# A change to a kernel

A Trainium2 kernel in Tile for eight cores. Each change is traced through the code before it is run; then its result is given, and at the end why.

## The inputs

From the reference program:

~~~python
kernel_name = 'mk_seq_preln_d1_jaxref_r4_e9ffb5'
~~~

The reference program's inputs, by name, type and shape, before any split over the cores:

~~~text
L0_attn_x: bfloat16 [2, 2048, 256]
L0_attn_Wq: bfloat16 [256, 256]
L0_attn_bq: bfloat16 [256]
L0_attn_Wk: bfloat16 [256, 256]
L0_attn_bk: bfloat16 [256]
L0_attn_Wv: bfloat16 [256, 256]
L0_attn_bv: bfloat16 [256]
L0_attn_Wo: bfloat16 [256, 256]
L0_attn_bo: bfloat16 [256]
L0_attn_decay_params: bfloat16 [16, 2]
L0_attn_mix_weights: bfloat16 [16, 2]
L0_ffn_W1: bfloat16 [1024, 256]
L0_ffn_b1: bfloat16 [1024]
L0_ffn_W2: bfloat16 [256, 1024]
L0_ffn_b2: bfloat16 [256]
~~~

## The kernel

This version passes the check below. Parts that the changes do not touch are left out, as marked.

~~~python
from concourse import mybir, bass
F = mybir.dt.float32
B = mybir.dt.bfloat16
A = mybir.AluOpType
AF = mybir.ActivationFunctionType
AX = mybir.AxisListType
ET = mybir.EngineType
PSUM = bass.MemoryType.PSUM
SHIFT = 50.0
EPS = 1e-5
SAFE_COUNT = 1024
def input_shard_spec():
    g = ("core_b", "hbm")
    return {
        "L0_attn_Wq": (g, None), "L0_attn_Wk": (g, None), "L0_attn_Wv": (g, None),
        "L0_attn_bq": (g,), "L0_attn_bk": (g,),
        "L0_attn_decay_params": (g, None), "L0_attn_mix_weights": (g, None),
    }
def kernel(tc, ins, outs):
    nc = tc.nc
    out = outs[0]
    x = ins["L0_attn_x"]
    G = [list(range(8))]
    pools = []
    def pool(**kw):
        p = tc.tile_pool(**kw)
        pools.append(p)
        return p.__enter__()
    cst = pool(name="cst", bufs=1)
# ... lines 30 to 34 left out
    def misc(shape, dt=F, name="m"):
        return mpool.tile(shape, dt, name=name, tag="misc")
# ... lines 37 to 39 left out
        def matmul(*a, **k):
            nmm[0] += 1
            return nc.tensor.matmul(*a, **k)
        @staticmethod
        def transpose(*a, **k):
            nmm[0] += 1
            return nc.tensor.transpose(*a, **k)
    pid = nc.sync.partition_id()
    bat = (pid >> 2).with_bounds(min_val=0, max_val=1)
    xb = [cst.tile([128, 4, 256], B, name=f"xb{i}") for i in range(4)]
    xv = x.rearrange("b (n t p) c -> (b n) p t c", n=4, t=4, p=128)
    def load_x(i):
        nc.sync.dma_start(out=xb[i][:], in_=xv[bass.ds(bat * 4 + i, 1)].rearrange("o p t c -> (o p) t c"))
    def vec(name):
        return ins["L0_" + name].rearrange("(o c) -> o c", o=1)
    small = cst.tile([128, 144], B, name="small")
    brow = small[:, 0:128].rearrange("p (a c) -> p a c", a=2)
    pf = small[:, 128:144].rearrange("p (k h n) -> p k h n", k=2, h=4)
    wqkv = cst.tile([64, 3, 256], B, name="wqkv")
# ... lines 59 to 64 left out
    nc.scalar.preload_act_table_set("natural_log_exp_and_others")
    nc.gpsimd.dma_start(out=brow[:, 1, :], in_=vec("attn_bk").broadcast_to([128, 64]))
    nc.gpsimd.dma_start(out=brow[:, 0, :], in_=vec("attn_bq").broadcast_to([128, 64]))
    nc.gpsimd.dma_start(out=wqkv[:, 2, :], in_=ins["L0_attn_Wv"][:, :])
    for i in range(1, 4):
        load_x(i)
    wo_ld = cst.tile([128, 2, 256], B, name="wo_ld")
    nc.sync.dma_start(out=wo_ld[:], in_=ins["L0_attn_Wo"].rearrange("(a p) c -> p a c", p=128))
    w1_ld = cst.tile([128, 8, 256], B, name="w1_ld")
    nc.sync.dma_start(out=w1_ld[:], in_=ins["L0_ffn_W1"].rearrange("(a p) c -> p a c", p=128))
    w2_ld = cst.tile([128, 2, 1024], B, name="w2_ld")
    nc.sync.dma_start(out=w2_ld[:], in_=ins["L0_ffn_W2"].rearrange("(a p) c -> p a c", p=128))
    borow = cst.tile([1, 256], B, name="borow")
    bvrow = cst.tile([1, 16, 16], B, name="bvrow")
    b1row = cst.tile([8, 128], B, name="b1row")
    b2row = cst.tile([1, 256], B, name="b2row")
    nc.sync.dma_start(out=borow[:], in_=vec("attn_bo"))
    nc.sync.dma_start(out=bvrow[:].rearrange("p a b -> p (a b)"), in_=vec("attn_bv"))
    nc.sync.dma_start(out=b1row[:], in_=ins["L0_ffn_b1"].rearrange("(k p) -> k p", p=128))
    nc.sync.dma_start(out=b2row[:], in_=vec("ffn_b2"))
    xres = cst.tile([128, 4, 256], B, name="xres")
# ... lines 86 to 90 left out
    ident = cst.tile([128, 128], B, name="ident")
    onesb = cst.tile([128, 512], B, name="onesb")
    epst = cst.tile([128, 1], F, name="epst")
    tio = cst.tile([128, 512], F, name="tio")
    tir = cst.tile([128, 512], F, name="tir")
    dio = cst.tile([128, 128], F, name="dio")
    dab = cst.tile([128, 128], F, name="dab")
    vaug = cst.tile([128, 16, 4, 32], B, name="vaug")
    nc.vector.memset(onesb[:], 1.0)
    nc.vector.memset(epst[:], EPS)
    nhalf = cst.tile([128, 1], F, name="nhalf")
    nc.gpsimd.memset(nhalf[:], -0.5)
    nc.gpsimd.affine_select(out=ident[:], in_=onesb[:, 0:128], pattern=[[-1, 128]], compare_op=A.is_equal,
                            fill=0.0, base=0, channel_multiplier=1)
    nc.gpsimd.iota(dio[:], pattern=[[1, 128]], base=0, channel_multiplier=-1, allow_small_or_imprecise_dtypes=True)
    nc.gpsimd.iota(tio[:], pattern=[[1, 512]], base=0, channel_multiplier=0, allow_small_or_imprecise_dtypes=True)
    nc.gpsimd.iota(tir[:], pattern=[[-1, 512]], base=512, channel_multiplier=0, allow_small_or_imprecise_dtypes=True)
    nc.vector.memset(vaug[:, :, :, 16:32], 1.0)
    qraw = [cst.tile([128, 512], B, name=f"qraw{i}") for i in range(4)]
    qup = [cst.tile([128, 512], B, name=f"qup{i}") for i in range(4)]
    qdn = [cst.tile([128, 512], B, name=f"qdn{i}") for i in range(4)]
    qdg = [cst.tile([128, 4, 512], B, name=f"qdg{i}") for i in range(4)]
    kraw = [cst.tile([128, 512], B, name=f"kraw{i}") for i in range(4)]
    k1a = [cst.tile([128, 512], B, name=f"k1a{i}") for i in range(4)]
    k1b = [cst.tile([128, 512], B, name=f"k1b{i}") for i in range(4)]
    xnT = [cst.tile([128, 2, 512], B, name=f"xnT{i}") for i in range(4)]
    ka = {}
    kb = {}
    wT = cst.tile([128, 2, 2, 4, 2, 16], B, name="wT")
    wvT = cst.tile([128, 2, 64], B, name="wvT")
    UP = cst.tile([128, 512], B, name="UP")
    DN = cst.tile([128, 512], B, name="DN")
    C = cst.tile([128, 2], F, name="C")
    mask = cst.tile([128, 4, 128], F, name="mask")
    woT = cst.tile([128, 4, 256], B, name="woT")
    w1T = cst.tile([128, 2, 1024], B, name="w1T")
    w2T = cst.tile([128, 8, 256], B, name="w2T")
    xrb = cst.tile([128, 4, 256], F, name="xrb")
    b2b = cst.tile([128, 256], F, name="b2b")
    b1c = cst.tile([128, 8], F, name="b1c")
    bsel8 = cst.tile([8, 8, 128], B, name="bsel8")
    lnst = [cst.tile([128, 4, 6], F, name=f"lnst{i}") for i in range(4)]
    lnmv = cst.tile([128, 4, 4, 2], F, name="lnmv")
    lnrs = cst.tile([128, 4, 4], F, name="lnrs")
    xn = [cst.tile([128, 4, 256], B, name=f"xn{i}") for i in range(4)]
    def bn(i, ts):
        for t in ts:
            nc.vector.bn_stats(lnst[i][:, t, :], xb[i][:, t, :])
    def aggr(i, ts):
        for t in ts:
            nc.vector.bn_aggr(lnmv[:, i, t, :], lnst[i][:, t, :])
    def stats(i):
        bn(i, range(4))
        aggr(i, range(4))
    def rstd(i, lo=0, hi=4):
        nc.scalar.activation(lnrs[:, i, lo:hi], lnmv[:, i, lo:hi, 1], AF.Ln, bias=epst[:])
        nc.scalar.activation(lnrs[:, i, lo:hi], lnrs[:, i, lo:hi], AF.Exp, scale=-0.5)
    def norm(i, ts=range(4), eng=None):
        for t in ts:
            (eng or nc.vector).tensor_scalar(xn[i][:, t, :], xb[i][:, t, :], lnmv[:, i, t, 0:1],
                                             lnrs[:, i, t:t + 1], A.subtract, A.mult)
    pcol = cst.tile([128, 8], F, name="pcol")
    mix4, qbc, kbc = pcol[:, 4:5], pcol[:, 2:3], pcol[:, 3:4]
    tails = {}
    def prep_start():
        V = nc.vector
        pr = cst.tile([128, 2, 4, 2], F, name="pr")
        dpc = cst.tile([128, 4, 2], F, name="dpc")
        mxx = cst.tile([128, 4, 1], F, name="mxx")
        mex = cst.tile([128, 4, 2], F, name="mex")
        eex = cst.tile([128, 4, 2], F, name="eex")
        msum = cst.tile([128, 4, 1], F, name="msum")
        sel8 = cst.tile([128, 8], F, name="sel8")
        sel64 = cst.tile([128, 4, 16], F, name="sel64")
        psel = cst.tile([128, 2, 8], F, name="psel")
        bsel = cst.tile([128, 2, 64], F, name="bsel")
        V.tensor_scalar(dpc[:], pf[:, 0], 0.01, 0.9999, A.max, A.min)
        nc.scalar.activation(pr[:, 0], dpc[:], AF.Ln)
        V.tensor_tensor(mxx[:], pf[:, 1, :, 0:1], pf[:, 1, :, 1:2], A.max)
        V.tensor_tensor(mex[:], pf[:, 1], mxx[:].broadcast_to([128, 4, 2]), A.subtract)
        nc.scalar.activation(eex[:], mex[:], AF.Exp)
        V.tensor_reduce(sel8[:], ident[:].rearrange("p (k d) -> p k d", d=16), AX.X, A.add)
        V.tensor_tensor(msum[:], eex[:, :, 0:1], eex[:, :, 1:2], A.add)
        nc.scalar.activation(msum[:], msum[:], AF.Ln)
        idv = ident[:].rearrange("p (h n d) -> p h n d", h=4, n=2)
        V.tensor_tensor(sel64[:], idv[:, :, 0, :], idv[:, :, 1, :], A.add)
        V.tensor_tensor(pr[:, 1], mex[:], msum[:].broadcast_to([128, 4, 2]), A.subtract)
        prv = pr[:].rearrange("p k h n -> p k (h n)")
        V.tensor_tensor(psel[:], prv, sel8[:].unsqueeze(1).broadcast_to([128, 2, 8]), A.mult)
        V.tensor_reduce(pcol[:, 0:2], psel[:], AX.X, A.add)
        lncol = pcol[:, 0:1]
        nc.scalar.activation(UP[:], tio[:], AF.Exp, scale=lncol)
        V.scalar_tensor_tensor(dab[:], dio[:], -1.0, dio[:], A.mult, A.max)
        mk8 = cst.tile([128, 4, 2, 128], F, name="mk8")
        tails["mk8"] = mk8
        prk = [pr[:, k, 0:3].unsqueeze(3).broadcast_to([128, 3, 2, 128]) for k in range(2)]
        nc.gpsimd.tensor_tensor(mk8[:, 0:3], dab[:].unsqueeze(1).unsqueeze(1).broadcast_to([128, 3, 2, 128]), prk[0],
                                A.mult)
        nc.gpsimd.tensor_tensor(mk8[:, 0:3], mk8[:, 0:3], prk[1], A.add)
        wm = opool.tile([128, 512], F, name="wm", tag="ops")
        wps = spool.tile([128, 3, 512], F, name="wps", tag="S")
        wpb = wps[:, 0, :].bitcast(B)
        for _ in range(8):
            warm(wm)
        for i in (1, 0, 2):
            for e in range(2):
                o = (i * 2 + e) * 64
                PE.transpose(wpb[:, o:o + 64], wqkv[:, i, e * 128:e * 128 + 128], ident[0:64, 0:64])
        for _ in range(5):
            warm(wm)
        bn(0, (0, 1))
        aggr(0, (0, 1))
        rstd(0, 0, 2)
        bn(0, (2, 3))
        aggr(0, (2, 3))
        nc.scalar.activation(DN[:], tir[:], AF.Exp, scale=lncol)
        rstd(0, 2, 4)
        nc.scalar.activation(mix4, pcol[:, 1:2], AF.Exp, bias=-1.3862943611198906)
        src = wpb[:, 0:256].rearrange("p (a h d) -> p a h d", a=4, h=4)
        wTv = wT[:].rearrange("p a b h n d -> p (a b) h n d")
        for n in range(2):
            V.tensor_copy(wTv[:, :, :, n, :], src)
        norm(0)
        ps = spool.tile([128, 3, 512], F, name="ps0", tag="S")
        tp, kp = ps[:, 0, :].bitcast(B), ps[:, 2, :]
        tq = wps[:, 2, :].bitcast(B)
        qp = misc([128, 512], name="qp")[:]
        for t in range(4):
            for e, d in ((0, tp), (1, tq)):
                PE.transpose(d[:, t * 128:t * 128 + 128], xn[0][:, t, e * 128:e * 128 + 128], ident[:])
        V.tensor_tensor(bsel[:], brow, sel64[:].rearrange("p h d -> p (h d)").unsqueeze(1).broadcast_to(
            [128, 2, 64]), A.mult)
        V.tensor_copy(xnT[0][:, 0, :], tp[:, 0:512])
        nc.scalar.activation(xnT[0][:, 1, :], tq[:, 0:512], AF.Copy)
        V.tensor_reduce(pcol[:, 2:4], bsel[:], AX.X, A.add)
        V.tensor_copy(wvT[:].rearrange("p a b -> p (a b)"), wpb[:, 256:384])
        for kind, pp in ((1, kp), (0, qp)):
            for e in range(2):
                PE.matmul(pp, lhsT=wT[:, kind, e].rearrange("p h n d -> p (h n d)"),
                          rhs=xnT[0][:, e, :], start=(e == 0), stop=(e == 1))
        nc.scalar.activation(mk8[:, 0:3], mk8[:, 0:3], AF.Exp)
        for n in range(2):
            nc.scalar.activation(mk8[:, 3, n], dab[:], AF.Exp, scale=pr[:, 0, 3, n:n + 1],
                                 bias=pr[:, 1, 3, n:n + 1])
        bn(1, (0, 1))
        V.tensor_tensor(mask[:, 0:3], mk8[:, 0:3, 0, :], mk8[:, 0:3, 1, :], A.add)
        V.tensor_scalar(kraw[0][:], kp, kbc, mix4, A.add, A.mult)
        nc.scalar.activation(qraw[0][:], qp, AF.Identity, bias=qbc)
        diag_k(0, V, (0,))
        diag_q(0, V, (0,))
        nc.gpsimd.tensor_tensor(mask[:, 3:4], mk8[:, 3:4, 0, :], mk8[:, 3:4, 1, :], A.add)
        bn(1, (2, 3))
        def pre1():
            diag_k(0, V, (1,))
            diag_q(0, V, (1,))
            aggr(1, range(4))
        def pre2():
            diag_q(0, V, (2,))
        def pre3():
            diag_q(0, V, (3,))
        def pre4():
            V.tensor_tensor(qdn[0][:], qraw[0][:], DN[:], A.mult)
            nc.scalar.activation(C[:, 0:1], lncol, AF.Exp, scale=512.0)
            nc.scalar.activation(C[:, 1:2], lncol, AF.Exp, scale=1024.0)
        return {1: pre1, 2: pre2, 3: pre3, 4: pre4}
    def warm(ps, n=512):
        PE.matmul(ps[:, 0:n], lhsT=onesb[:, 0:128], rhs=onesb[:, 0:n], start=True, stop=True)
    def diag_k(i, eng, which=(0, 1)):
        kv4 = kraw[i][:].rearrange("p (a c) -> p a c", a=4)
        if 0 in which:
            eng.tensor_tensor(k1a[i][:].rearrange("p (a c) -> p a c", a=4), kv4,
                              DN[:, 384:512].unsqueeze(1).broadcast_to([128, 4, 128]), A.mult)
        if 1 in which:
            eng.tensor_tensor(k1b[i][:].rearrange("p (a c) -> p a c", a=4), kv4,
                              UP[:, 0:128].unsqueeze(1).broadcast_to([128, 4, 128]), A.mult)
    def diag_q(i, eng, cs=range(4)):
        for c in cs:
            if c < 3:
                eng.tensor_tensor(qdg[i][:, c, 128 * (c + 1):512], qraw[i][:, 128 * (c + 1):512],
                                  UP[:, 0:128 * (3 - c)], A.mult)
            if c > 0:
                eng.tensor_tensor(qdg[i][:, c, 0:128 * c], qraw[i][:, 0:128 * c],
                                  DN[:, 512 - 128 * c:512], A.mult)
    def kver(i, a, m):
        d = ka if a else kb
        if (i, 0) not in d:
            t = cst.tile([128, 512], B, name=f"k{'a' if a else 'b'}{i}_0")
            nc.vector.tensor_tensor(t[:], kraw[i][:], DN[:] if a else UP[:], A.mult)
            d[i, 0] = t
        if (i, m) not in d:
            t = cst.tile([128, 512], B, name=f"k{'a' if a else 'b'}{i}_{m}")
            nc.vector.tensor_scalar(t[:], d[i, 0][:], C[:, m - 1:m], None, A.mult)
            d[i, m] = t
    def vproj(i):
        vp = misc([128, 4, 64], name="vp")
        for t in range(4):
            for e in range(2):
                PE.matmul(vp[:, t, :], lhsT=xnT[i][:, e, t * 128:t * 128 + 128], rhs=wvT[:, e, :],
                                 start=(e == 0), stop=(e == 1))
        return nc.vector.tensor_copy(vaug[:, 4 * i:4 * i + 4, :, 0:16], vp[:].rearrange("p t (h d) -> p t h d", h=4))
    def prep_k(i):
        tp = misc([128, 512], name="tp")[:].bitcast(B)
        for e in range(2):
            for t in range(4):
                o = e * 512 + t * 128
                PE.transpose(tp[:, o:o + 128], xn[i][:, t, e * 128:e * 128 + 128], ident[:])
            if e == 0:
                yield
        nc.vector.tensor_copy(xnT[i][:, 0, :], tp[:, 0:512])
        nc.vector.tensor_copy(xnT[i][:, 1, :], tp[:, 512:1024])
        yield
        pp = misc([128, 512], name="pp")[:]
        for e in range(2):
            PE.matmul(pp, lhsT=wT[:, 1, e].rearrange("p h n d -> p (h n d)"), rhs=xnT[i][:, e, :],
                             start=(e == 0), stop=(e == 1))
            if e == 0:
                yield
        nc.vector.tensor_scalar(kraw[i][:], pp, kbc, mix4, A.add, A.mult)
        kver(i, False, i - 1)
        yield
        late[0] = vproj(i)
        yield
    def prep_q(i):
        pp = misc([128, 512], name="pq")[:]
        for e in range(2):
            PE.matmul(pp, lhsT=wT[:, 0, e].rearrange("p h n d -> p (h n d)"), rhs=xnT[i][:, e, :],
                             start=(e == 0), stop=(e == 1))
            if e == 0:
                yield
        nc.vector.tensor_scalar(qraw[i][:], pp, qbc, None, A.add)
        nc.vector.tensor_tensor(qup[i][:], qraw[i][:], UP[:], A.mult)
        if i < 3:
            nc.vector.tensor_tensor(qdn[i][:], qraw[i][:], DN[:], A.mult)
        diag_k(i, nc.gpsimd)
        diag_q(i, nc.gpsimd)
        with tc.issue_after(anchor[0].ins):
            for X in range(i):
                kver(X, True, i - X - 1)
            for X in range(i + 1, 4):
                kver(X, False, X - i - 1)
        yield
    quant = {}
    asum = {}
    thrs = {}
    def absum(nm, w_ld):
        w = w_ld[:].rearrange("p a b -> p (a b)")
        asum[nm] = cst.tile([128, 4], F, name="asum" + nm)
        for k in range(4):
            with tc.issue_after(late[0].ins):
                nc.vector.tensor_reduce(asum[nm][:, k:k + 1], w[:, 512 * k:512 * k + 512], AX.X, A.add,
                                        apply_absolute_value=True)
            yield
    def thresholds(nm):
        ahl = cst.tile([128, 2, 4], B, name="ahl" + nm)
        nc.vector.tensor_copy(ahl[:, 0], asum[nm][:])
        nc.vector.tensor_tensor(ahl[:, 1], asum[nm][:], ahl[:, 0], A.subtract)
        yield
        ps = misc([128, 8], name="gps")
        PE.matmul(ps[:], lhsT=onesb[:, 0:128], rhs=ahl[:].rearrange("p a b -> p (a b)"), start=True, stop=True)
        gsum = cst.tile([128, 1], F, name="gsum" + nm)
        nc.vector.tensor_reduce(gsum[:], ps[:], AX.X, A.add)
        thr = cst.tile([128, 2], F, name="thr" + nm)
        nc.vector.tensor_scalar(thr[:, 0:1], gsum[:], 0.5 / 262144.0, 0.5 * EPS, A.mult, A.add)
        nc.vector.tensor_scalar(thr[:, 1:2], thr[:, 0:1], -1.0, None, A.mult)
        thrs[nm] = thr
        yield
    def quantise(nm, w_ld):
        w = w_ld[:].rearrange("p a b -> p (a b)")
        thr = thrs[nm]
        neg = wrk.tile([128, 2048], B, name="neg", bufs=1)
        for k in range(4):
            s = slice(512 * k, 512 * k + 512)
            nc.vector.tensor_scalar(neg[:, s], w[:, s], thr[:, 1:2], None, A.is_lt)
            nc.vector.scalar_tensor_tensor(w[:, s], w[:, s], thr[:, 0:1], neg[:, s], A.is_gt, A.subtract)
            yield
        quant[nm] = w
    def prep_wo():
        wop = cst.tile([128, 2, 16, 32], B, name="wop")
        nc.gpsimd.memset(wop[:], 0.0)
        nc.gpsimd.tensor_copy(wop[:, :, :, 0:16], wo_ld[:].rearrange("p a (h d) -> p a h d", h=16))
        nc.gpsimd.tensor_copy(bsel8[:], ident[0:8, 0:8].unsqueeze(2).broadcast_to([8, 8, 128]))
        bvp = cst.tile([1, 16, 32], B, name="bvp")
        nc.gpsimd.memset(bvp[:], 0.0)
        nc.gpsimd.tensor_copy(bvp[:, :, 0:16], bvrow[:])
        yield
        ps = misc([128, 512], name="wops")[:].bitcast(B)
        for g in range(4):
            for a in range(2):
                o = g * 256 + a * 128
                PE.transpose(ps[:, o:o + 128], wop[:, a, 4 * g:4 * g + 4, :].rearrange("p h d -> p (h d)"),
                                    ident[:])
            if g == 1:
                yield
        nc.vector.tensor_copy(woT[:].rearrange("p a b -> p (a b)"), ps)
        yield
        ps = misc([128, 512], name="bps")[:]
        for g in range(4):
            PE.matmul(ps[:, g:g + 1], lhsT=bvp[:, 4 * g:4 * g + 4, :].rearrange("p h d -> p (h d)"),
                             rhs=onesb[0:1, 0:1], start=True, stop=True)
        PE.matmul(ps[:, 8:16], lhsT=b1row[:], rhs=ident[0:8, 0:8], start=True, stop=True)
        PE.matmul(ps[:, 256:512], lhsT=onesb[0:1, 0:128], rhs=b2row[:], start=True, stop=True)
        bvc = cst.tile([128, 4], B, name="bvc")
        nc.vector.tensor_copy(bvc[:], ps[:, 0:4])
        nc.vector.tensor_copy(b1c[:], ps[:, 8:16])
        nc.vector.tensor_copy(b2b[:], ps[:, 256:512])
        yield
        ps = misc([128, 256], name="bps2")[:]
        PE.matmul(ps, lhsT=onesb[0:1, 0:128], rhs=borow[:], start=True, stop=False)
        for g in range(4):
            PE.matmul(ps, lhsT=bvc[:, g:g + 1].broadcast_to([128, 128]), rhs=woT[:, g, :], start=False,
                             stop=(g == 3))
        bob = cst.tile([128, 256], F, name="bob")
        tails["bob"] = bob
        nc.vector.tensor_copy(bob[:], ps)
        for i in range(4):
            nc.gpsimd.tensor_tensor(xrb[:, i, :], xres[:, i, :], bob[:], A.add)
        yield
    def prep_w1():
        pos = quant["1"]
        for hf in range(2):
            ps = misc([128, 512], name="wtp")[:].bitcast(B)
            for k in range(8):
                PE.transpose(ps[:, k * 128:k * 128 + 128],
                                    pos[:, k * 256 + hf * 128:k * 256 + hf * 128 + 128], ident[:])
                if k == 3:
                    yield
            for k in range(2):
                nc.vector.tensor_copy(w1T[:, hf, 512 * k:512 * k + 512], ps[:, 512 * k:512 * k + 512])
            yield
# ... lines 420 to 431 left out
                                      ps[:, 512 * k:512 * k + 512])
            yield
    oT = [cst.tile([128, 16, 32], B, name=f"oT{i}") for i in range(2)]
    for t in oT:
        nc.gpsimd.memset(t[:], 0.0)
    snd = [cst.tile([128, 8, 64], B, name=f"snd{i}") for i in range(4)]
    rcv = [cst.tile([128, 8, 64], B, name=f"rcv{i}") for i in range(4)]
    wgat = nc.dram_tensor("wgat", [64, 8, 768], B)
    sgat = nc.dram_tensor("sgat", [128, 8, 144], B)
    oka = cst.tile([128, 2, 4], F, name="oka")
    okg = cst.tile([128, 8, 8], B, name="okg")
    okf = cst.tile([128, 8], B, name="okf")
    nc.gpsimd.memset(okf[:], 1.0)
    fin = [cst.tile([128, 256], B, name=f"fin{i}") for i in range(4)]
    gat = [cst.tile([128, 8, 256], B, name=f"gat{i}") for i in range(4)]
    units = [(I, J, h) for I in range(4) for J in range(16) for h in range(4)]
    groups = [units[k:k + 3] for k in range(0, len(units), 3)]
    opsum = {}
    anchor = [None]
    def scores(gi, filled):
        sp = spool.tile([128, 3, 512], F, name="sp", tag="S")
        diag = {}
        if not filled:
            warm(sp[:, 0, :])
        warm(sp[:, 1, :], 256)
        for u, (I, J, h) in enumerate(groups[gi]):
            X, c = J // 4, J % 4
            hs = slice(32 * h, 32 * h + 32)
            cs = slice(128 * c, 128 * c + 128)
            if X < I:
                PE.matmul(sp[:, u, :], lhsT=ka[X, I - X - 1][hs, cs], rhs=qup[I][hs, :], start=True, stop=True)
            elif X > I:
                PE.matmul(sp[:, u, :], lhsT=kb[X, X - I - 1][hs, cs], rhs=qdn[I][hs, :], start=True, stop=True)
            else:
                PE.matmul(sp[:, u, cs], lhsT=kraw[X][hs, cs], rhs=qraw[I][hs, cs], start=True, stop=True)
                if c < 3:
                    PE.matmul(sp[:, u, 128 * (c + 1):512], lhsT=k1a[X][hs, cs],
                                     rhs=qdg[I][hs, c, 128 * (c + 1):512], start=True, stop=True)
                if c > 0:
                    PE.matmul(sp[:, u, 0:128 * c], lhsT=k1b[X][hs, cs],
                                     rhs=qdg[I][hs, c, 0:128 * c], start=True, stop=True)
                diag.setdefault(c, []).append((u, h))
        with tc.high_priority():
            for c, lst in diag.items():
                u0, h0 = lst[0]
                n = len(lst)
                v = sp[:, u0:u0 + n, 128 * c:128 * c + 128]
                anchor[0] = nc.vector.tensor_tensor(v, v, mask[:, h0:h0 + n, :], A.mult)
        return sp
    def expo(gi, sp):
        n = len(groups[gi])
        p = ppool.tile([128, 3, 512], B, name="p")
        nc.scalar.activation(p[:, 0:n, :], sp[:, 0:n, :], AF.Exp, bias=-SHIFT)
        return p
    def pv(batch):
        for (I, J, h), p, u in batch:
            if (J, h) == (0, 0):
                opsum[I] = opool.tile([128, 512], F, name="ops")
            PE.matmul(opsum[I][32 * h:32 * h + 32, :], lhsT=vaug[:, J, h, :], rhs=p[:, u, :],
                             start=(J == 0), stop=(J == 15), skip_group_check=True)
            if (J, h) == (15, 3):
                finish_attn(I)
    def finish_attn(I):
        with tc.high_priority():
            t1 = wrk.tile([128, 16, 32], F, name="t1")
            nc.vector.transpose(t1[:].rearrange("p a b -> p (a b)"), opsum[I][:])
            rl = wrk.tile([128, 16], F, name="rl")
            nc.vector.reciprocal(rl[:], t1[:, :, 16])
            nc.vector.tensor_tensor(oT[I % 2][:, :, 0:16], t1[:, :, 0:16],
                                    rl[:].unsqueeze(2).broadcast_to([128, 16, 16]), A.mult)
            nc.vector.transpose(snd[I][:].rearrange("p a b -> p (a b)"),
                                oT[I % 2][:].rearrange("p a b -> p (a b)"))
            inc = cc.remote_dma_broadcast_einops(rcv[I][:], snd[I][:], remote_sem=cc.sems[I],
                                                 rearrange="R p S f -> S p R f")
            cc.wait_inc(cc.sems[I], inc, acquire=[rcv[I][:]])
        t1s[I] = t1
        if I == 3:
            check_attn(I)
            okv = cst.tile([128, 2, 4], F, name="okv")
            nc.vector.tensor_scalar(okv[:, 0], oka[:, 0], 1e36, None, A.is_le)
            nc.vector.tensor_scalar(okv[:, 1], oka[:, 1], 1e-25, None, A.is_ge)
            nc.vector.tensor_reduce(okf[:, 0:1], okv[:].rearrange("p a b -> p (a b)"), AX.X, A.min)
            inc = cc.remote_dma_broadcast_einops(okg[:], okf[:], remote_sem=cc.sems[8], repeat="R p f -> S p R f")
            cc.wait_inc(cc.sems[8], inc, acquire=[okg[:]])
    t1s = {}
    def check_attn(I):
        t1 = t1s.pop(I)
        nc.vector.tensor_reduce(oka[:, 0, I:I + 1], t1[:, :, 0:17], AX.XY, A.add, apply_absolute_value=True)
        nc.vector.tensor_reduce(oka[:, 1, I:I + 1], t1[:, :, 16], AX.X, A.min)
    def b1_rows(hf, hp):
        PE.matmul(hp, lhsT=b1row[:], rhs=bsel8[:, 4 * hf:4 * hf + 4, :].rearrange("p a b -> p (a b)"), start=True,
                  stop=False, skip_group_check=True)
    def ffn(I, tb=None):
        last = I == 3
# ... lines 526 to 538 left out
        x1 = wrk.tile([128, 256], F, name="x1")
        nc.vector.tensor_tensor(x1[:], yp, xrb[:, I, :], A.add)
        st = wrk.tile([128, 6], F, name="st2")
        mv = wrk.tile([128, 2], F, name="mv2")
        rs = wrk.tile([128, 1], F, name="rs2")
        nc.vector.bn_stats(st[:], x1[:])
        nc.vector.bn_aggr(mv[:], st[:])
        if not last:
            nc.gpsimd.tensor_tensor(rs[:], mv[:, 1:2], epst[:], A.add)
            nc.gpsimd.tensor_tensor(rs[:], rs[:], nhalf[:], A.pow)
        x1b = wrk.tile([128, 256], F, name="x1b")
        nc.gpsimd.tensor_tensor(x1b[:], x1[:], b2b[:], A.add)
        yield
        yield
        if last:
            nc.scalar.activation(rs[:], mv[:, 1:2], AF.Ln, bias=epst[:])
            nc.scalar.activation(rs[:], rs[:], AF.Exp, scale=-0.5)
        z = wrk.tile([128, 256], B, name="z")
        nc.vector.tensor_scalar(z[:], x1[:], mv[:, 0:1], rs[:], A.subtract, A.mult)
        yield
        zp = (tb[1][:] if last else misc([128, 512], name="zp")[:]).bitcast(B)
# ... lines 560 to 563 left out
        zT = wrk.tile([128, 2, 128], B, name="zT")
        nc.vector.tensor_copy(zT[:].rearrange("p a b -> p (a b)"), zp[:, 0:256])
        yield
        hTs = [wrk.tile([128, 4, 128], B, name=f"hT{k}") for k in range(2)]
        for hf in range(2):
# ... lines 569 to 571 left out
            for k in range(4):
                ft = hf * 4 + k
                o = hp[:, k * 128:k * 128 + 128]
                for e in range(2):
                    PE.matmul(o, lhsT=w1T[:, e, ft * 128:ft * 128 + 128], rhs=zT[:, e, :], start=False,
                              stop=(e == 1), skip_group_check=True)
                if k == 1:
# ... lines 579 to 608 left out
    def safe_path():
        sp1 = tc.tile_pool(name="safe", bufs=1)
        sb = sp1.__enter__()
        sp2 = tc.tile_pool(name="safeps", bufs=1, space=PSUM)
        pp = sp2.__enter__()
        S4 = pp.tile([128, 4, 512], F, name="S4")
        T2 = [pp.tile([128, 1024], B, name=f"T2{k}") for k in range(2)]
        m0 = pp.tile([128, 512], F, name="m0")
        m1 = pp.tile([128, 512], F, name="m1")
        ival = sb.tile([128, 4], F, name="ival")
        ao = sb.tile([128, 16, 4, 4, 32], B, name="ao")
        qall = qdg[0][:].rearrange("p a c -> p (a c)")
        kall = qdg[1][:].rearrange("p a c -> p (a c)")
        dst = sb.tile([128, 2048], F, name="dst")
        e0 = sb.tile([128, 2048], F, name="e0")
# ... lines 624 to 626 left out
        pr = sb.tile([128, 2, 4, 2], F, name="pr2")
        dpc = sb.tile([128, 4, 2], F, name="dpc2")
        mxx = sb.tile([128, 4, 1], F, name="mxx2")
        mex = sb.tile([128, 4, 2], F, name="mex2")
        eex = sb.tile([128, 4, 2], F, name="eex2")
        bsel = sb.tile([128, 2, 64], F, name="bsel2")
        bcol = sb.tile([128, 2], F, name="bcol")
        rmx = sb.tile([128, 1], F, name="rmx")
        lsum = sb.tile([128, 1], F, name="lsum")
        sel64 = sb.tile([128, 4, 16], F, name="sel642")
        xt = sb.tile([128, 256], B, name="xt")
        st = sb.tile([128, 6], F, name="st3")
        mv = sb.tile([128, 2], F, name="mv3")
        rs = sb.tile([128, 1], F, name="rs3")
        x1 = sb.tile([128, 256], F, name="x13")
        z = sb.tile([128, 256], B, name="z3")
        aT = sb.tile([128, 4, 128], B, name="aT")
        zT = sb.tile([128, 2, 128], B, name="zT3")
        hT = sb.tile([128, 8, 128], B, name="hT3")
        fo = sb.tile([128, 256], B, name="fo")
        wl = sb.tile([64, 768], B, name="wl")
        sl = sb.tile([128, 144], B, name="sl")
        qit = sb.tile([128, 128], B, name="qit")
        aot = sb.tile([128, 512], B, name="aot")
        V = nc.vector
# ... lines 652 to 654 left out
        for b in range(2):
# ... lines 656 to 664 left out
            for r in range(4):
# ... lines 666 to 705 left out
                with tc.For_i(0, 16, 1) as it:
# ... lines 707 to 736 left out
                    V.tensor_scalar(ival[:], ival[:], 128.0, None, A.add)
            with tc.For_i(0, 16, 1) as it:
                nc.sync.dma_start(out=xt[:], in_=x[b, bass.ds(it * 128, 128), :])
                V.tensor_copy(aot[:], ao[:, bass.ds(it, 1)].rearrange("p o r h d -> p (o r h d)"))
# ... lines 741 to 748 left out
                V.bn_aggr(mv[:], st[:])
                nc.scalar.activation(rs[:], mv[:, 1:2], AF.Ln, bias=epst[:])
                nc.scalar.activation(rs[:], rs[:], AF.Exp, scale=-0.5)
                V.tensor_scalar(z[:], x1[:], mv[:, 0:1], rs[:], A.subtract, A.mult)
                for e in range(2):
                    PE.transpose(T2[1][:, e * 128:e * 128 + 128], z[:, e * 128:e * 128 + 128], ident[:])
# ... lines 755 to 767 left out
                nc.sync.dma_start(out=out[b, bass.ds(it * 128, 128), :], in_=fo[:])
        sp2.__exit__(None, None, None)
        sp1.__exit__(None, None, None)
    with tc.collective(replica_groups=G, shared_outs=[t[:] for t in rcv + gat + [okg]] + [wgat[:, :, :], sgat[:, :, :]], sems=12) as cc, \
            tc.manual_schedule(engines={ET.PE, ET.Activation}):
        dv = tc.manual_schedule(engines={ET.DVE})
        dv.__enter__()
        pre = prep_start()
        late = [None]
        def chain():
            for g in (prep_k(1), prep_k(2), prep_k(3), prep_q(1), thresholds("1"), thresholds("2"), prep_wo(), prep_q(2),
                      prep_w1(), prep_w2(), prep_q(3)):
                yield from g
        def side_chain():
            for nm, w_ld in (("1", w1_ld), ("2", w2_ld)):
                yield from absum(nm, w_ld)
            for nm, w_ld in (("1", w1_ld), ("2", w2_ld)):
                while nm not in thrs:
                    yield
                yield from quantise(nm, w_ld)
        side = side_chain()
        bg = chain()
        done = {"bg": False}
        filled = [False]
        def step():
            filled[0] = False
            if not done["bg"]:
                try:
                    n0 = nmm[0]
                    next(bg)
                    filled[0] = nmm[0] > n0
                    return
                except StopIteration:
                    done["bg"] = True
            while ready:
                try:
                    n0 = nmm[0]
                    next(ready[0])
                    filled[0] = nmm[0] > n0
                    return
                except StopIteration:
                    ready.pop(0)
        ready = []
        pvq = []
        waiting = []
        ng = len(groups)
        fin_step = {}
        for gi in range(ng):
            if gi in (1, 4):
                pre[gi]()
            if gi == 30:
                inc = cc.remote_dma_broadcast_einops(wgat[:, :, :], wqkv[:].rearrange("p a c -> p (a c)"),
                                                     remote_sem=cc.sems[9], repeat="R p f -> S p R f")
                cc.wait_inc(cc.sems[9], inc, acquire=[wgat[:, :, :]])
            if gi == 34:
                inc = cc.remote_dma_broadcast_einops(sgat[:, :, :], small[:], remote_sem=cc.sems[10],
                                                     repeat="R p f -> S p R f")
                cc.wait_inc(cc.sems[10], inc, acquire=[sgat[:, :, :]])
            if gi == 8:
                dv.__exit__(None, None, None)
            sp = scores(gi, filled[0])
            p = expo(gi, sp)
            if gi == 0:
                vproj(0)
            if gi == 1:
                rstd(1)
                pre[2]()
                pre[3]()
            if gi == 2:
                norm(1)
                bn(2, range(4))
            if gi == 3:
                aggr(2, range(4))
                rstd(2)
            if gi == 4:
                norm(2)
            if gi == 5:
                bn(3, range(4))
            if gi == 6:
                aggr(3, range(4))
                rstd(3)
            if gi == 7:
                norm(3)
            waiting.append((gi, [(u, p, k) for k, u in enumerate(groups[gi])]))
            while waiting and waiting[0][0] <= gi - 2:
                pvq.extend(waiting.pop(0)[1])
            if len(pvq) >= 4:
                b, pvq = pvq[:4], pvq[4:]
                pv(b)
                for (I, J, h), _, _ in b:
                    if (J, h) == (15, 3):
                        fin_step[I] = gi
            for I, s in fin_step.items():
                if gi == s + 3:
                    with tc.issue_after(anchor[0].ins):
                        check_attn(I)
            for I, s in list(fin_step.items()):
                if gi >= s + 4:
                    ready.append(ffn(I))
                    del fin_step[I]
            if gi < 2:
                warm(misc([128, 512], name="wmi"))
                continue
            step()
            if gi in (2, 3):
                step()
            if gi >= 8:
                next(side, None)
        for _, l in waiting:
            pvq.extend(l)
# ... lines 878 to 883 left out
        for _ in range(3):
            pools.pop().__exit__(None, None, None)
        tpool = pool(name="tps", bufs=1, space=PSUM)
        tb = [tpool.tile([128, 512], F, name=f"tb{k}") for k in range(6)]
# ... lines 888 to 893 left out
        oki = cst.tile([1, 1], mybir.dt.int32, name="oki")
        okr = cst.tile([1, 1], F, name="okr")
        nc.vector.tensor_reduce(okr[:], okp, AX.X, A.add)
        nc.vector.tensor_copy(oki[:], okr[:])
    while len(pools) > 1:
        pools.pop().__exit__(None, None, None)
    safe = nc.values_load(oki[0:1, 0:1], min_val=0, max_val=1024)
    with tc.If(safe < SAFE_COUNT):
        safe_path()
    pools.pop().__exit__(None, None, None)
~~~

## The check

Each version is built for the chip and then run in the instruction-level simulator with its race detector on. The run must end, and the outputs must be finite and agree with the reference within bounds. A version can fail by a data race, a semaphore race, a deadlock, NaN or inf, wrong values, a read of memory that it has not written, or a refusal by the build. The simulator fills memory that was never written with NaN and refuses most reads of bytes that still belong to an earlier tile. Tile gives a tile its slot at its first write; tiles of one tag take their slots in the order in which the code first writes them, while other ready work may be reordered; a deadlock over slots is found when the kernel is built.

## Change 1, to the kernel above

~~~diff
--- before.py
+++ after.py
@@ -98,7 +98,7 @@
     vaug = cst.tile([128, 16, 4, 32], B, name="vaug")
     nc.vector.memset(onesb[:], 1.0)
     nc.vector.memset(epst[:], EPS)
-    nhalf = cst.tile([128, 1], F, name="nhalf")
+    nhalf = cst.tile([128, 4], F, name="nhalf")
     nc.gpsimd.memset(nhalf[:], -0.5)
     nc.gpsimd.affine_select(out=ident[:], in_=onesb[:, 0:128], pattern=[[-1, 128]], compare_op=A.is_equal,
                             fill=0.0, base=0, channel_multiplier=1)
@@ -120,6 +120,7 @@
     wvT = cst.tile([128, 2, 64], B, name="wvT")
     UP = cst.tile([128, 512], B, name="UP")
     DN = cst.tile([128, 512], B, name="DN")
+    UPm = cst.tile([128, 512], B, name="UPm")
     C = cst.tile([128, 2], F, name="C")
     mask = cst.tile([128, 4, 128], F, name="mask")
     woT = cst.tile([128, 4, 256], B, name="woT")
@@ -145,6 +146,9 @@
     def rstd(i, lo=0, hi=4):
         nc.scalar.activation(lnrs[:, i, lo:hi], lnmv[:, i, lo:hi, 1], AF.Ln, bias=epst[:])
         nc.scalar.activation(lnrs[:, i, lo:hi], lnrs[:, i, lo:hi], AF.Exp, scale=-0.5)
+    def rstd_pool(i):
+        nc.gpsimd.tensor_scalar(lnrs[:, i, :], lnmv[:, i, :, 1], EPS, None, A.add)
+        nc.gpsimd.tensor_tensor(lnrs[:, i, :], lnrs[:, i, :], nhalf[:], A.pow)
     def norm(i, ts=range(4), eng=None):
         for t in ts:
             (eng or nc.vector).tensor_scalar(xn[i][:, t, :], xb[i][:, t, :], lnmv[:, i, t, 0:1],
@@ -198,18 +202,18 @@
                 PE.transpose(wpb[:, o:o + 64], wqkv[:, i, e * 128:e * 128 + 128], ident[0:64, 0:64])
         for _ in range(5):
             warm(wm)
+        src = wpb[:, 0:256].rearrange("p (a h d) -> p a h d", a=4, h=4)
+        wTv = wT[:].rearrange("p a b h n d -> p (a b) h n d")
         bn(0, (0, 1))
         aggr(0, (0, 1))
         rstd(0, 0, 2)
+        for n in range(2):
+            nc.scalar.activation(wTv[:, :, :, n, :], src, AF.Copy)
         bn(0, (2, 3))
         aggr(0, (2, 3))
+        rstd(0, 2, 4)
         nc.scalar.activation(DN[:], tir[:], AF.Exp, scale=lncol)
-        rstd(0, 2, 4)
         nc.scalar.activation(mix4, pcol[:, 1:2], AF.Exp, bias=-1.3862943611198906)
-        src = wpb[:, 0:256].rearrange("p (a h d) -> p a h d", a=4, h=4)
-        wTv = wT[:].rearrange("p a b h n d -> p (a b) h n d")
-        for n in range(2):
-            V.tensor_copy(wTv[:, :, :, n, :], src)
         norm(0)
         ps = spool.tile([128, 3, 512], F, name="ps0", tag="S")
         tp, kp = ps[:, 0, :].bitcast(B), ps[:, 2, :]
@@ -218,51 +222,84 @@
         for t in range(4):
             for e, d in ((0, tp), (1, tq)):
                 PE.transpose(d[:, t * 128:t * 128 + 128], xn[0][:, t, e * 128:e * 128 + 128], ident[:])
-        V.tensor_tensor(bsel[:], brow, sel64[:].rearrange("p h d -> p (h d)").unsqueeze(1).broadcast_to(
+        V.tensor_tensor(bsel[:], brow[:], sel64[:].rearrange("p h d -> p (h d)").unsqueeze(1).broadcast_to(
             [128, 2, 64]), A.mult)
         V.tensor_copy(xnT[0][:, 0, :], tp[:, 0:512])
         nc.scalar.activation(xnT[0][:, 1, :], tq[:, 0:512], AF.Copy)
         V.tensor_reduce(pcol[:, 2:4], bsel[:], AX.X, A.add)
-        V.tensor_copy(wvT[:].rearrange("p a b -> p (a b)"), wpb[:, 256:384])
-        for kind, pp in ((1, kp), (0, qp)):
+        for kind, pp in ((0, qp), (1, kp)):
             for e in range(2):
                 PE.matmul(pp, lhsT=wT[:, kind, e].rearrange("p h n d -> p (h n d)"),
                           rhs=xnT[0][:, e, :], start=(e == 0), stop=(e == 1))
         nc.scalar.activation(mk8[:, 0:3], mk8[:, 0:3], AF.Exp)
+        nc.gpsimd.tensor_tensor(mask[:, 0:3], mk8[:, 0:3, 0, :], mk8[:, 0:3, 1, :], A.add)
+        nc.scalar.activation(qraw[0][:], qp, AF.Identity, bias=qbc)
         for n in range(2):
             nc.scalar.activation(mk8[:, 3, n], dab[:], AF.Exp, scale=pr[:, 0, 3, n:n + 1],
                                  bias=pr[:, 1, 3, n:n + 1])
-        bn(1, (0, 1))
-        V.tensor_tensor(mask[:, 0:3], mk8[:, 0:3, 0, :], mk8[:, 0:3, 1, :], A.add)
-        V.tensor_scalar(kraw[0][:], kp, kbc, mix4, A.add, A.mult)
-        nc.scalar.activation(qraw[0][:], qp, AF.Identity, bias=qbc)
-        diag_k(0, V, (0,))
+        nc.gpsimd.tensor_tensor(mask[:, 3:4], mk8[:, 3:4, 0, :], mk8[:, 3:4, 1, :], A.add)
+        bn(1, (0, 1, 2))
+        V.tensor_scalar(kraw[0][:, 0:256], kp[:, 0:256], kbc, mix4, A.add, A.mult)
         diag_q(0, V, (0,))
-        nc.gpsimd.tensor_tensor(mask[:, 3:4], mk8[:, 3:4, 0, :], mk8[:, 3:4, 1, :], A.add)
-        bn(1, (2, 3))
-        def pre1():
-            diag_k(0, V, (1,))
-            diag_q(0, V, (1,))
-            aggr(1, range(4))
-        def pre2():
-            diag_q(0, V, (2,))
-        def pre3():
-            diag_q(0, V, (3,))
-        def pre4():
-            V.tensor_tensor(qdn[0][:], qraw[0][:], DN[:], A.mult)
-            nc.scalar.activation(C[:, 0:1], lncol, AF.Exp, scale=512.0)
-            nc.scalar.activation(C[:, 1:2], lncol, AF.Exp, scale=1024.0)
-        return {1: pre1, 2: pre2, 3: pre3, 4: pre4}
+        diag_k(0, V, (0,), (0, 2))
+        diag_k(0, V, (1,), (1, 2))
+        diag_q(0, V, (1,))
+        def after(gi):
+            if gi == 0:
+                V.tensor_scalar(kraw[0][:, 256:512], kp[:, 256:512], kbc, mix4, A.add, A.mult)
+                nc.scalar.activation(UPm[:], UP[:], AF.Copy, scale=mix4)
+                nc.scalar.activation(C[:, 0:1], lncol, AF.Exp, scale=512.0)
+                nc.scalar.activation(C[:, 1:2], lncol, AF.Exp, scale=1024.0)
+            if gi == 1:
+                diag_k(0, V, (0,), (2, 3))
+                diag_k(0, V, (1,), (2, 4))
+                diag_q(0, V, (2,))
+                V.tensor_copy(wvT[:].rearrange("p a b -> p (a b)"), wpb[:, 256:384])
+                bn(1, (3,))
+                aggr(1, range(4))
+                rstd_pool(1)
+            if gi == 2:
+                diag_q(0, V, (3,))
+                norm(1, (0, 1))
+                vproj(0)
+            if gi == 3:
+                norm(1, (2, 3))
+                V.tensor_tensor(qdn[0][:], qraw[0][:], DN[:], A.mult)
+            if gi == 4:
+                step()
+                step()
+                bn(2, (0, 1))
+                step()
+                step()
+            if gi == 5:
+                bn(2, (2, 3))
+                aggr(2, range(4))
+                rstd_pool(2)
+            if gi == 6:
+                norm(2)
+            if gi == 7:
+                step()
+                bn(3, range(4))
+            if gi == 8:
+                aggr(3, range(4))
+                rstd_pool(3)
+                for t in oT:
+                    nc.gpsimd.memset(t[:], 0.0)
+                nc.gpsimd.memset(okf[:], 1.0)
+            if gi == 9:
+                norm(3)
+        return after
     def warm(ps, n=512):
         PE.matmul(ps[:, 0:n], lhsT=onesb[:, 0:128], rhs=onesb[:, 0:n], start=True, stop=True)
-    def diag_k(i, eng, which=(0, 1)):
-        kv4 = kraw[i][:].rearrange("p (a c) -> p a c", a=4)
+    def diag_k(i, eng, which=(0, 1), cs=(0, 4)):
+        c0, c1 = cs
+        kv4 = kraw[i][:].rearrange("p (a c) -> p a c", a=4)[:, c0:c1]
         if 0 in which:
-            eng.tensor_tensor(k1a[i][:].rearrange("p (a c) -> p a c", a=4), kv4,
-                              DN[:, 384:512].unsqueeze(1).broadcast_to([128, 4, 128]), A.mult)
+            eng.tensor_tensor(k1a[i][:].rearrange("p (a c) -> p a c", a=4)[:, c0:c1], kv4,
+                              DN[:, 384:512].unsqueeze(1).broadcast_to([128, c1 - c0, 128]), A.mult)
         if 1 in which:
-            eng.tensor_tensor(k1b[i][:].rearrange("p (a c) -> p a c", a=4), kv4,
-                              UP[:, 0:128].unsqueeze(1).broadcast_to([128, 4, 128]), A.mult)
+            eng.tensor_tensor(k1b[i][:].rearrange("p (a c) -> p a c", a=4)[:, c0:c1], kv4,
+                              UP[:, 0:128].unsqueeze(1).broadcast_to([128, c1 - c0, 128]), A.mult)
     def diag_q(i, eng, cs=range(4)):
         for c in cs:
             if c < 3:
@@ -305,8 +342,11 @@
                              start=(e == 0), stop=(e == 1))
             if e == 0:
                 yield
+        t = cst.tile([128, 512], B, name=f"kb{i}_0")
+        nc.vector.scalar_tensor_tensor(t[:], pp, kbc, UPm[:], A.add, A.mult)
+        kb[i, 0] = t
+        kver(i, False, i - 1)
         nc.vector.tensor_scalar(kraw[i][:], pp, kbc, mix4, A.add, A.mult)
-        kver(i, False, i - 1)
         yield
         late[0] = vproj(i)
         yield
@@ -432,8 +472,6 @@
                                       ps[:, 512 * k:512 * k + 512])
             yield
     oT = [cst.tile([128, 16, 32], B, name=f"oT{i}") for i in range(2)]
-    for t in oT:
-        nc.gpsimd.memset(t[:], 0.0)
     snd = [cst.tile([128, 8, 64], B, name=f"snd{i}") for i in range(4)]
     rcv = [cst.tile([128, 8, 64], B, name=f"rcv{i}") for i in range(4)]
     wgat = nc.dram_tensor("wgat", [64, 8, 768], B)
@@ -441,7 +479,6 @@
     oka = cst.tile([128, 2, 4], F, name="oka")
     okg = cst.tile([128, 8, 8], B, name="okg")
     okf = cst.tile([128, 8], B, name="okf")
-    nc.gpsimd.memset(okf[:], 1.0)
     fin = [cst.tile([128, 256], B, name=f"fin{i}") for i in range(4)]
     gat = [cst.tile([128, 8, 256], B, name=f"gat{i}") for i in range(4)]
     units = [(I, J, h) for I in range(4) for J in range(16) for h in range(4)]
@@ -499,14 +536,15 @@
             nc.vector.reciprocal(rl[:], t1[:, :, 16])
             nc.vector.tensor_tensor(oT[I % 2][:, :, 0:16], t1[:, :, 0:16],
                                     rl[:].unsqueeze(2).broadcast_to([128, 16, 16]), A.mult)
-            nc.vector.transpose(snd[I][:].rearrange("p a b -> p (a b)"),
-                                oT[I % 2][:].rearrange("p a b -> p (a b)"))
+            snt = nc.vector.transpose(snd[I][:].rearrange("p a b -> p (a b)"),
+                                      oT[I % 2][:].rearrange("p a b -> p (a b)"))
             inc = cc.remote_dma_broadcast_einops(rcv[I][:], snd[I][:], remote_sem=cc.sems[I],
                                                  rearrange="R p S f -> S p R f")
             cc.wait_inc(cc.sems[I], inc, acquire=[rcv[I][:]])
         t1s[I] = t1
         if I == 3:
-            check_attn(I)
+            with tc.issue_after(snt.ins):
+                check_attn(I)
             okv = cst.tile([128, 2, 4], F, name="okv")
             nc.vector.tensor_scalar(okv[:, 0], oka[:, 0], 1e36, None, A.is_le)
             nc.vector.tensor_scalar(okv[:, 1], oka[:, 1], 1e-25, None, A.is_ge)
@@ -545,7 +583,7 @@
         nc.vector.bn_aggr(mv[:], st[:])
         if not last:
             nc.gpsimd.tensor_tensor(rs[:], mv[:, 1:2], epst[:], A.add)
-            nc.gpsimd.tensor_tensor(rs[:], rs[:], nhalf[:], A.pow)
+            nc.gpsimd.tensor_tensor(rs[:], rs[:], nhalf[:, 0:1], A.pow)
         x1b = wrk.tile([128, 256], F, name="x1b")
         nc.gpsimd.tensor_tensor(x1b[:], x1[:], b2b[:], A.add)
         yield
@@ -770,9 +808,9 @@
         sp1.__exit__(None, None, None)
     with tc.collective(replica_groups=G, shared_outs=[t[:] for t in rcv + gat + [okg]] + [wgat[:, :, :], sgat[:, :, :]], sems=12) as cc, \
             tc.manual_schedule(engines={ET.PE, ET.Activation}):
-        dv = tc.manual_schedule(engines={ET.DVE})
+        dv = tc.manual_schedule(engines={ET.DVE, ET.Pool})
         dv.__enter__()
-        pre = prep_start()
+        after = prep_start()
         late = [None]
         def chain():
             for g in (prep_k(1), prep_k(2), prep_k(3), prep_q(1), thresholds("1"), thresholds("2"), prep_wo(), prep_q(2),
@@ -813,8 +851,6 @@
         ng = len(groups)
         fin_step = {}
         for gi in range(ng):
-            if gi in (1, 4):
-                pre[gi]()
             if gi == 30:
                 inc = cc.remote_dma_broadcast_einops(wgat[:, :, :], wqkv[:].rearrange("p a c -> p (a c)"),
                                                      remote_sem=cc.sems[9], repeat="R p f -> S p R f")
@@ -823,31 +859,11 @@
                 inc = cc.remote_dma_broadcast_einops(sgat[:, :, :], small[:], remote_sem=cc.sems[10],
                                                      repeat="R p f -> S p R f")
                 cc.wait_inc(cc.sems[10], inc, acquire=[sgat[:, :, :]])
-            if gi == 8:
+            if gi == 11:
                 dv.__exit__(None, None, None)
             sp = scores(gi, filled[0])
             p = expo(gi, sp)
-            if gi == 0:
-                vproj(0)
-            if gi == 1:
-                rstd(1)
-                pre[2]()
-                pre[3]()
-            if gi == 2:
-                norm(1)
-                bn(2, range(4))
-            if gi == 3:
-                aggr(2, range(4))
-                rstd(2)
-            if gi == 4:
-                norm(2)
-            if gi == 5:
-                bn(3, range(4))
-            if gi == 6:
-                aggr(3, range(4))
-                rstd(3)
-            if gi == 7:
-                norm(3)
+            after(gi)
             waiting.append((gi, [(u, p, k) for k, u in enumerate(groups[gi])]))
             while waiting and waiting[0][0] <= gi - 2:
                 pvq.extend(waiting.pop(0)[1])
@@ -868,10 +884,9 @@
             if gi < 2:
                 warm(misc([128, 512], name="wmi"))
                 continue
-            step()
-            if gi in (2, 3):
+            if gi >= 5:
                 step()
-            if gi >= 8:
+            if gi >= 9:
                 next(side, None)
         for _, l in waiting:
             pvq.extend(l)
~~~

### Trace

1. The hunks in order.
   - `nhalf` grows from [128,1] to [128,4].
   - New SBUF tile `UPm`, 1 KiB per partition.
   - New `rstd_pool`: GpSimd add and pow on `lnmv`/`lnrs`.
   - In `prep_start`, the `wT` copies move from DVE to ACT and come earlier, and `rstd(0, 2, 4)` goes before `DN`.
   - `brow` becomes `brow[:]`. The `wvT` copy leaves the prologue. The q projection precedes the k projection. The `mask[:, 0:3]` add goes to Pool. `kraw[0]` is written in two halves.
   - `pre1` to `pre4` become `after(gi)`, called after `scores` and `expo`.
   - `diag_k` gains a block range `cs`.
   - `prep_k` builds `kb[i, 0]` directly from PSUM with `UPm`.
   - The `oT` and `okf` memsets move to `after(8)`.
   - `check_attn(3)` is queued behind the `snd` transpose. `ffn` reads `nhalf[:, 0:1]`.
   - The manual schedule covers DVE and Pool, and ends at gi 11 instead of 8.
   - The step counts per gi change.

2. `nhalf` and `rstd_pool`. `lnrs[:, i, :]`, `lnmv[:, i, :, 1]` and `nhalf[:]` are all [128,4] fp32 in SBUF. GpSimd touches no PSUM here. The `nhalf` memset covers all four columns. For i=1, `aggr(1, range(4))` stands just before `rstd_pool(1)`. Its `bn` calls cover tiles 0 to 2 in the prologue and tile 3 in `after(1)`. `ffn` takes column 0. Closed.

3. Diagonal readiness. Groups hold three units.
   - Group 0 is J=0, h=0..2. It needs `kraw[0]` columns 0:128, `k1a` block 0 and `qdg` c=0. All are written in the prologue (`kraw[0][:, 0:256]`, `diag_k(0, V, (0,), (0, 2))`, `diag_q(0, V, (0,))`).
   - Group 1 adds c=1: `k1a` block 1, `k1b` block 1 and `qdg` c=1. All are in the prologue.
   - Group 2 reaches c=2: the second `kraw` half comes in `after(0)`; `k1a` block 2, `k1b` blocks 2 and 3 and `qdg` c=2 come in `after(1)`.
   - Group 4 is c=3: `qdg` c=3 comes in `after(2)`.
   Every value is written in program order before it is read.

4. Is `kb[1, 0]` present when group 5, (0,3,3),(0,4,0),(0,4,1), asks for it? `after(4)` makes four steps of `prep_k(1)`. The fourth runs the second K matmul and writes `kb[1, 0]`. `qdn[0]` is written in `after(3)`, `UPm` in `after(0)`, and `xn[1]` by `after(3)`. Present.
   For i=2, the step at gi 6 starts the transposes after `norm(2)` in `after(6)`. Gi 7 makes two steps and gi 8 the fourth, which writes `kb[2, 1]`. J=8 first appears at unit 32, group 10. For i=3, `norm(3)` is in `after(9)`, the first step is at gi 10 and the fourth at gi 13. J=12 first appears at group 16. Closed.

5. Algebra of `kb[i, 0]`: (pp + kbc) * UP * mix4 equals the old kraw * UP up to bf16 rounding. The fused operation has one PSUM tensor input, `pp`, and an SBUF input, `UPm`, which the Trainium skill's PSUM page allows (at most one PSUM tensor input for a VectorE instruction). Closed.

6. V projection for tile 0. `wvT` is written in `after(1)` and `vproj(0)` runs in `after(2)`. At gi 2 the queue holds 3 units, so the first `pv` is at gi 3. The values come in time. However, the source of `wvT` is `wpb[:, 256:384]`, and `wpb` is part of `wps`, a tile of `spool` tag "S". Its last reader has moved behind `scores(0)` and `scores(1)`, so its slot must be followed.

7. How many "S" slots are there? The pool lines are left out, but the size bounds them. [128, 3, 512] fp32 is 6 KiB per partition, three of the eight 2 KiB banks. Three slots would need nine banks. `opool` and `mpool` also need a bank each, so at most two slots fit. The code before the change holds `wps` and `ps0` together (`tq` lies in `wps`, `tp` in `ps0`), so there are exactly two. The tiles of the tag, by first write, are `wps`, `ps0`, `sp` of gi 0, `sp` of gi 1.

8. When does each of the first two tiles become free?
   - Before the change, `wps` was last read by the prologue's `wvT` copy and other prologue copies, and `ps0` by `V.tensor_scalar(kraw[0][:], kp, ...)`. All stood before `scores(0)`.
   - After the change, `ps0` is last read by `V.tensor_scalar(kraw[0][:, 256:512], kp[:, 256:512], ...)` under `if gi == 0` in `after`, since `kp = ps[:, 2, :]`.
   - `wps` is last read by the `wvT` copy under `if gi == 1`.
   A tile's release depends on all of its accessors, so neither slot is free before those instructions run.

9. Can `sp` of gi 0 get a slot? Its first write is on PE: `warm(sp[:, 0, :])` if `filled` is false, which it is at gi 0. That write needs `ps0` or `wps` released. The earlier of the two releases needs the `kraw` half in `after(0)`, a DVE instruction.
   In the loop the order is `sp = scores(gi, filled[0])`, `p = expo(gi, sp)`, `after(gi)`. `scores(0)` contains the DVE product `nc.vector.tensor_tensor(v, v, mask[:, h0:h0 + n, :], A.mult)` on `sp`, written before the `kraw` half. DVE is under `tc.manual_schedule(engines={ET.DVE, ET.Pool})` until gi 11, so it keeps the written order.

10. The ring by hand: PE `warm(sp)` waits for the release of `ps0`. The release waits for DVE `kraw[0][:, 256:512]`. That instruction stands on DVE behind the mask product of gi 0. The mask product waits for the PE scores of gi 0, which stand behind `warm(sp)`. The ring closes. The other slot only lengthens it: the `wvT` copy stands behind the mask products of gi 0 and gi 1.

11. Could the DVE order be relaxed? `tc.high_priority()` surrounds the mask product, which would only draw it earlier. Nothing in the code moves the `kraw` half ahead of it, and `dv.__exit__` comes at gi 11. Could a third slot escape? Step 7 rules it out by banks. So no slot can be freed.

12. Remaining places.
    - The `oT` and `okf` memsets at gi 8 precede `finish_attn(0)`, which needs 64 units (group 21). Closed.
    - `check_attn(3)` behind `snt` depends only on an earlier DVE instruction. Closed.
    - `wT` copies on ACT read `wpb` after its transposes and write before the projections. Closed.
    - `mask[:, 0:3]` on Pool waits for one ACT Exp placed before it, and `mask[:, 3:4]` for the later pair. ACT waits for nothing from Pool after them. Closed.
    - `step` inside `after` is a name of the enclosing `kernel`, bound before the first call. Closed.

13. Forecast. The one fault found is the slot ring of steps 7 to 10. It holds on every schedule that keeps DVE in written order, and it is met while the slots of gi 0 are handed out, before anything runs. The version should fail as a deadlock found by the build. The remaining doubt is whether manual scheduling is as strict as its use in the code implies.

Verdict before the run: it deadlocks (chance of passing: 7 in 100).

### Result

The version deadlocked.

~~~text
concourse.bass_interp.DeadlockException: Deadlock detected!
Tile sp_352 (needed by I-353, InstMatmult from kernel.py::42) is waiting for a slot of tag 'S' of pool 'sps' (bufs=2); all of that tag's slots are held by ps0_319, wps_279.
If the tiles on a line above must be live at the same time, raise bufs= for their tag or give some of them another tag.
Core 0, ins I-354, InstMatmult from kernel.py::42 deadlocked waiting for instruction I-353, InstMatmult from kernel.py::42 to start in instruction I-354
Core 0, ins I-355, InstMatmult from kernel.py::42 deadlocked waiting for instruction I-354, InstMatmult from kernel.py::42 to start in instruction I-355
~~~

## Trying a fix

Steps 7 to 10 found this ring: sp_352, the scores tile of gi 0, waits at I-353 for one of the two "S" slots held by ps0_319 and wps_279. Their last readers in after(0) and after(1) stand behind gi 0's mask product. Both reads go back before scores(0), where the halves stay split.

~~~diff
--- before.py
+++ after.py
@@ -245,7 +245,8 @@
         diag_k(0, V, (1,), (1, 2))
         diag_q(0, V, (1,))
+        V.tensor_scalar(kraw[0][:, 256:512], kp[:, 256:512], kbc, mix4, A.add, A.mult)
+        V.tensor_copy(wvT[:].rearrange("p a b -> p (a b)"), wpb[:, 256:384])
         def after(gi):
             if gi == 0:
-                V.tensor_scalar(kraw[0][:, 256:512], kp[:, 256:512], kbc, mix4, A.add, A.mult)
                 nc.scalar.activation(UPm[:], UP[:], AF.Copy, scale=mix4)
                 nc.scalar.activation(C[:, 0:1], lncol, AF.Exp, scale=512.0)
@@ -255,5 +256,4 @@
                 diag_k(0, V, (1,), (2, 4))
                 diag_q(0, V, (2,))
-                V.tensor_copy(wvT[:].rearrange("p a b -> p (a b)"), wpb[:, 256:384])
                 bn(1, (3,))
                 aggr(1, range(4))
~~~

Every reader of ps0 and wps now stands before scores(0) and waits only for prologue work, so both slots come free for the tiles of gi 0 and gi 1. No tile or byte is added. Later work keeps its order: kb[1, 0] is written in after(4), kb[2, 1] at gi 8, both before use. The main doubt is a second fault, in the Pool order or the left-out lines, that the build never reached. Chance of passing: 87 in 100.

The patched version passed the check.

The run confirms that the build finds slots for the "S" tiles and that the check passes; the patched version was not run on a chip. The patch cures the ring. It gives up the deferral of the second `kraw[0]` half and of the `wvT` copy past `scores(0)`. Moving either read alone would, by the code, free one slot, and one free slot is enough to open the ring.

## Why change 1 failed

The rule, from the code and the message: a tile holds its slot until its last access, and the tag's two slots are shared by `wps`, `ps0` and every `sp`. The ring closes only because both holders are read last behind the product that needs `sp`. In the original kernel the `wvT` copy and the whole `kraw[0]` write both stood in the prologue, before `scores(0)`.

On a chip. The build stops while the instructions are being ordered, so no program exists and nothing reaches a chip.

The trace in hindsight. The forecast of the trace was right. Steps 7 to 10 decided it, but step 10 is false where it says "The other slot only lengthens it": the late `wvT` copy is necessary for the deadlock. Had `wps` been free before `scores(0)`, `sp` of gi 0 could have taken its slot, and the `kraw` half could have followed the mask product. Step 7 rested on left-out pool lines but bounded them by banks, and the message bears its count out. The failing run is what step 13's kept written order on DVE predicts. Step 12's "ACT waits for nothing from Pool after them" holds only of direct waits: `expo(0)` waits, through the DVE mask product, for the `mask` add on Pool. That add waits only for work placed before it, so no ring follows. The places of steps 2 to 5 and 12, apart from the second `kraw` half of step 3, stand in the patched version, which passed.

To carry over. When a change moves the last access of a pool tile later, count the tag's slots and check that at least one is freed without waiting for the tile that needs it.
